# A change to a kernel

A Trainium2 kernel in Tile for eight cores. Each change is traced through the code before it is run; then its result is given, and at the end why.

## The inputs

From the reference program:

~~~python
kernel_name = 'mk_adj_ffn_d1_adj_256_592363'
~~~

The reference program's inputs, by name, type and shape, before any split over the cores:

~~~text
x: bfloat16 [2708, 256]
adj: bfloat16 [2708, 2708]
L0_gnn_gat_W: bfloat16 [3, 256, 256]
L0_gnn_gat_a: bfloat16 [3, 512, 1]
L0_gnn_edge_Wih: bfloat16 [768, 256]
L0_gnn_edge_Whh: bfloat16 [768, 256]
L0_gnn_edge_bih: bfloat16 [768]
L0_gnn_edge_bhh: bfloat16 [768]
L0_gnn_node_Wih: bfloat16 [768, 256]
L0_gnn_node_Whh: bfloat16 [768, 256]
L0_gnn_node_bih: bfloat16 [768]
L0_gnn_node_bhh: bfloat16 [768]
L0_ffn_Wr: bfloat16 [256, 8]
L0_ffn_br: bfloat16 [8]
L0_ffn_W1: bfloat16 [8, 256, 512]
L0_ffn_b1: bfloat16 [8, 512]
L0_ffn_W2: bfloat16 [8, 512, 256]
L0_ffn_b2: bfloat16 [8, 256]
L0_ffn_gamma: bfloat16 [256]
L0_ffn_beta: bfloat16 [256]
~~~

## The kernel

This version passes the check below.

~~~python
import contextlib
import ml_dtypes
import numpy as np
import concourse.bass as bass
from concourse import mybir
from concourse.alu_op_type import AluOpType as OP
from concourse.masks import make_identity
from concourse.mybir import ActivationFunctionType as AF
N, H, NH, F, E = 2708, 256, 3, 512, 8
R = 340
NB = 22
RT = [(0, 128), (128, 128), (256, 84)]
BIG = 1e30
GROUP = [list(range(8))]
f32, bf = mybir.dt.float32, mybir.dt.bfloat16
UNITS = [(t, i, 128, [(i, 128 * t, 0, 128)]) for t in range(2) for i in range(NH)]
UNITS += [(2, 3, 126, [(0, 256, 0, 84), (1, 256, 84, 42)]), (3, 4, 126, [(1, 298, 0, 42), (2, 256, 42, 84)])]
def cb(b):
    return 128 * b if b < 21 else N - 128
def input_shard_spec():
    return {}
def _consts():
    c = np.zeros((128, 5 * 128 + 168), np.float32)
    for u in UNITS:
        for i, r0, p0, n in u[3]:
            for row in (i, 6 + i):
                c[row, 128 * u[1] + p0 : 128 * u[1] + p0 + n] = 1.0
    for k, u in enumerate(UNITS[6:]):
        pat = c[:, 640 + 84 * k : 724 + 84 * k]
        pat[:] = 1.0
        for i, r0, p0, n in u[3]:
            for j in range(n):
                pat[p0 + j, r0 - 256 + j] = 0.0
    d = np.zeros((128, 128 + 7), np.float32)
    d[:, 0:128] = np.eye(128)
    for g in range(4):
        for i in range(3):
            for l in range(2):
                d[32 * g + 3 * l + i, 128 + i] = -1.0
                d[32 * g + 6 + 3 * l + i, 128 + 3 + i] = -1.0
        d[32 * g + 12, 128 + 6] = 1.0
    return c.astype(ml_dtypes.bfloat16), d
def kernel(tc, ins, outs):
    nc = tc.nc
    V, S, G, T, Y = nc.vector, nc.scalar, nc.gpsimd, nc.tensor, nc.sync
    x, adj, out = ins["x"], ins["adj"], outs[0]
    AXX = mybir.AxisListType.X
    pid = nc.partition_id()
    last = pid // 7
    def within(e, lo, hi):
        return nc.s_assert_within(e, lo, hi, skip_runtime_bounds_check_because="pid is below 8")
    start = [within(pid * R + 128 * t - last * 12, 0, N - RT[t][1]) for t in range(3)]
    start42 = within(pid * R + 298 - last * 12, 0, N - 42)
    lnst = [within(pid * 384 + 128 * t - last * (2688 + 128 * t - 2580), 0, N - 128) for t in range(3)]
    shift = within(12 - last * 12, 0, 12)
    cblob_d, cblobf_d = (nc.inline_tensor(c, name=f"cblob{k}") for k, c in enumerate(_consts()))
    with (
        contextlib.ExitStack() as stack,
        tc.sbuf_pool(name="w", bufs=1) as w,
        tc.sbuf_pool(name="ov", bufs=1) as ov,
        tc.sbuf_pool(name="tmp", bufs=2) as tmp,
        tc.psum_pool(name="ps", bufs=4) as ps,
        tc.psum_pool(name="pg", bufs=2) as pg,
        tc.psum_pool(name="pa", bufs=1) as pa,
    ):
        def bank(name, dt=f32):
            return ps.tile([128, 512 if dt == f32 else 1024], dt, name=name, tag="sc")
        ENG = mybir.EngineType
        stack.enter_context(tc.manual_schedule(engines={ENG.PE, ENG.Activation, ENG.DVE, ENG.Pool, ENG.SP}))
        X6 = w.tile([128, 6, H], bf, name="X6")
        G.memset(X6[:, 5, :], 0.0)
        gw = w.tile([128, NH, 2, H], bf, name="gw")
        S.dma_start(out=gw[:], in_=ins["L0_gnn_gat_W"][:, :, :].rearrange("i (h p) g -> p i h g", p=128))
        aq = w.tile([12, 128], bf, name="aq")
        S.dma_start(out=aq[:], in_=ins["L0_gnn_gat_a"][:, :, :].rearrange("i (q p) o -> (i q) (p o)", p=128))
        for t in range(3):
            Y.dma_start(out=X6[:, t, :], in_=x[bass.ds(lnst[t], 128), :])
        A_r = [w.tile([128, N], bf, name=f"A_r{t}") for t in range(3)]
        for t, (o, n) in enumerate(RT):
            Y.dma_start(out=A_r[t][0:n, :], in_=adj[bass.ds(start[t], n), :])
        cbl = w.tile([128, 808], bf, name="cbl")
        cblf = w.tile([128, 135], f32, name="cblf")
        Y.dma_start(out=cblf[:], in_=cblobf_d[:, :])
        Y.dma_start(out=cbl[:], in_=cblob_d[:, :])
        identf, comb = cblf[:, 0:128], cblf[:, 128:135]
        gsh = w.tile([96, 4, H], bf, name="gsh")
        for k, nm in enumerate(["edge_Wih", "edge_Whh", "node_Wih", "node_Whh"]):
            for g in range(3):
                Y.dma_start(out=gsh[32 * g : 32 * g + 32, k], in_=ins["L0_gnn_" + nm][bass.ds(within(pid * 32 + 256 * g, 0, 736), 32), :])
        for t, (o, n) in enumerate(RT):
            Y.dma_start(out=X6[0:n, 3 + t, :], in_=x[bass.ds(start[t], n), :])
        brow = w.tile([2, 2, 2, 512], bf, name="brow")
        for k in range(2):
            G.memset(brow[:, k, 1], 0.0)
        for k, g_ in enumerate(["edge", "node"]):
            bih, bhh = ins[f"L0_gnn_{g_}_bih"], ins[f"L0_gnn_{g_}_bhh"]
            for j, b_ in enumerate((bih, bhh)):
                Y.dma_start(out=brow[j : j + 1, k, 0, :], in_=b_[0:512].unsqueeze(0))
                Y.dma_start(out=brow[j : j + 1, k, 1, 256 * j : 256 * j + 256], in_=b_[512:768].unsqueeze(0))
        ident = w.tile([128, 128], bf, name="ident")
        make_identity(nc, ident[:])
        ones = w.tile([128, 128], bf, name="ones")
        G.memset(ones[:], 1.0)
        nhalf = w.tile([128, 4], f32, name="nhalf")
        G.memset(nhalf[:], -0.5)
        noti = w.tile([128, 128], bf, name="noti")
        V.tensor_scalar(out=noti[:], in0=ident[:], scalar1=-1.0, scalar2=1.0, op0=OP.mult, op1=OP.add)
        warm = w.tile([128, 1], f32, name="warm")
        S.activation(out=warm[:], in_=ones[:, 0:1], func=AF.Exp)
        zp = pg.tile([128, 512], f32, name="zp", tag="g")
        V.memset(zp[:], 0.0)
        esend = w.tile([12, 176 + 12 + R], f32, name="esend")
        vown = w.tile([128, 3, 26], bf, name="vown")
        dcol = w.tile([128, 3], f32, name="dcol")
        G.memset(vown[:, :, 12:13], 0.0)
        G.memset(vown[:, :, 25:26], 1.0)
        G.memset(dcol[:], 0.0)
        G.memset(esend[:], 0.0)
        mv = w.tile([128, 6, 2], f32, name="mv")
        rstd = w.tile([128, 6], f32, name="rstd")
        hh = w.tile([128, 6, H], bf, name="hh")
        def rsqrt(dst, src, p, k):
            G.tensor_scalar(out=dst, in0=src, scalar1=1e-5, scalar2=None, op0=OP.add)
            G.tensor_tensor(out=dst, in0=dst, in1=nhalf[0:p, 0:k], op=OP.pow)
        def layer_stats(src, mvs, rs, k):
            st6 = tmp.tile([128, k, 6], f32, name=f"st{k}")
            for t in range(k):
                V.bn_stats(out=st6[:, t], in_=src[:, t])
            for t in range(k):
                V.bn_aggr(out=mvs[:, t], in_=st6[:, t])
            rsqrt(rs, mvs[:, :, 1], 128, k)
        def norm_rows(t):
            V.tensor_scalar(out=hh[:, t], in0=X6[:, t], scalar1=mv[:, t, 0:1], scalar2=rstd[:, t : t + 1], op0=OP.subtract, op1=OP.mult)
        def gather(dst, src, pat):
            with tc.collective(replica_groups=GROUP, shared_outs=[dst], sems=1) as cc:
                inc = cc.remote_dma_broadcast_einops(dst, src, remote_sem=cc.sems[0], repeat=pat)
                cc.wait_inc(cc.sems[0], 16, acquire=[dst])
        A_T = w.tile([128, NB, R], bf, name="A_T")
        P_T = ov.tile([128, NB, R], bf, name="P_T", offset=0)
        M_T = ov.tile([128, NB, R], bf, name="M_T", offset=14976)
        dup = 128 - (N - 21 * 128)
        CH = ((0, 8), (8, 8), (16, 6))
        dj = w.tile([128, 128], bf, name="dj")
        def adj_diag(t):
            o, n = RT[t]
            dia = A_r[t][0:n, bass.ds(start[t], n)]
            V.tensor_tensor_reduce(out=dj[0:n, 0:n], in0=dia, in1=ident[0:n, 0:n], scale=1.0, scalar=0.0, op0=OP.mult, op1=OP.add, accum_out=dcol[0:n, t : t + 1])
            V.tensor_tensor(out=dia, in0=dia, in1=noti[0:n, 0:n], op=OP.mult)
        def adj_T(t, c):
            o, n = RT[t]
            b0, nb = CH[c]
            tp = bank("tpa", bf)
            tp3 = tp[:].rearrange("p (b c) -> p b c", b=8)
            for b in range(b0, b0 + nb):
                T.transpose(tp3[:, b - b0, 0:n], A_r[t][0:n, cb(b) : cb(b) + 128], ident[0:n, 0:n])
            dst = A_T[:, b0 : b0 + nb, o : o + n]
            (V.tensor_copy if c == 2 and t else S.copy)(dst, tp3[:, 0:nb, 0:n])
            if c == 2:
                G.memset(A_T[0:dup, 21, o : o + n], 0.0)
        def adj_masks(t, c, m_eng):
            o, n = RT[t]
            b0, nb = CH[c]
            src = A_T[:, b0 : b0 + nb, o : o + n]
            V.tensor_scalar(out=P_T[:, b0 : b0 + nb, o : o + n], in0=src, scalar1=0.0, scalar2=None, op0=OP.is_gt)
            m_eng.tensor_scalar(out=M_T[:, b0 : b0 + nb, o : o + n], in0=src, scalar1=0.0, scalar2=None, op0=OP.is_lt)
        def logits(cols, blocks=range(NB)):
            for m, Z_T in enumerate((P_T, M_T)):
                for b in blocks:
                    j = b % 4
                    T.matmul(zp[32 * j : 32 * j + 13, cols], lhsT=vb[:, b, 13 * m : 13 * m + 13], rhs=Z_T[:, b, cols], start=(m == 0 and b < 4), stop=(m == 1 and b + 4 >= NB), tile_position=(0, 32 * j))
        vall = w.tile([128, 8, 3, 26], bf, name="vall")
        hall = w.tile([128, 8, 3, H], bf, name="hall", tag="hall")
        vb = vall[:].rearrange("p s t k -> p (s t) k")
        hb = hall[:].rearrange("p s t k -> p (s t) k")
        L = ov.tile([12, 8, 182 + R], f32, name="L", offset=91264)
        if True:
            layer_stats(X6[:, 0:3], mv[:, 0:3], rstd[:, 0:3], 3)
            aqp = bank("aqp", bf)
            T.transpose(aqp[:, 0:12], aq[:], ident[0:12, 0:12])
            WT = ov.tile([128, NH, 2, 2, 128], bf, name="WT", offset=42240)
            wt_flat = WT[:].rearrange("p i a b c -> p (i a b c)")
            tpw = [bank(f"tpw{k}", bf) for k in range(2)]
            k = 0
            for i in range(NH):
                for a_ in range(2):
                    for b_ in range(2):
                        T.transpose(tpw[k // 6][:, 128 * (k % 6) : 128 * (k % 6) + 128], gw[:, i, b_, 128 * a_ : 128 * a_ + 128], ident[:])
                        k += 1
            aT = w.tile([128, 12], bf, name="aT")
            V.tensor_copy(aT[:], aqp[:, 0:12])
            S.copy(wt_flat[:, 0:768], tpw[0][:, 0:768])
            S.copy(wt_flat[:, 768:1536], tpw[1][:, 0:768])
            xtp = bank("xtp", bf)
            for t in range(3):
                for b_ in range(2):
                    T.transpose(xtp[:, 128 * (2 * t + b_) : 128 * (2 * t + b_) + 128], X6[:, t, 128 * b_ : 128 * b_ + 128], ident[:])
            xT = w.tile([128, 6, 128], bf, name="xT")
            S.copy(xT[:], xtp[:, 0:768].rearrange("p (k c) -> p k c", k=6))
            wap = bank("wap")
            for b_ in range(2):
                for i in range(NH):
                    for a_ in range(2):
                        T.matmul(wap[:, 6 * b_ + i : 6 * b_ + i + 4 : 3], lhsT=WT[:, i, a_, b_], rhs=aT[:, 4 * i + a_ : 4 * i + a_ + 3 : 2], start=(a_ == 0), stop=(a_ == 1))
            wahl = w.tile([128, 2, 12], bf, name="wahl")
            wap3 = wap[:, 0:12].rearrange("p (b k) -> p b k", b=2)
            V.tensor_copy(wahl[:, :, 0:6], wap3)
            V.tensor_tensor(out=wahl[:, :, 6:12], in0=wap3, in1=wahl[:, :, 0:6], op=OP.subtract)
            adj_diag(0)
            vp = bank("vp")
            for t in range(3):
                for b_ in range(2):
                    T.matmul(vp[:, 12 * t : 12 * t + 12], lhsT=xT[:, 2 * t + b_], rhs=wahl[:, b_], start=(b_ == 0), stop=(b_ == 1))
            for b_ in range(2):
                T.matmul(vp[:, 36:48], lhsT=ones[:], rhs=wahl[:, b_], start=(b_ == 0), stop=(b_ == 1))
            vp4 = vp[:, 0:48].rearrange("p (t h k) -> p t h k", t=4, h=2)
            vhi = w.tile([128, 4, 6], f32, name="vhi")
            V.tensor_copy(vhi[:], vp4[:, :, 0])
            vs4 = w.tile([128, 4, 6], f32, name="vs4")
            V.tensor_tensor(out=vs4[:], in0=vp4[:, :, 1], in1=vhi[:], op=OP.add)
            vf = w.tile([128, 3, 6], f32, name="vf")
            V.tensor_tensor(out=vf[:], in0=mv[:, 0:3, 0:1].broadcast_to([128, 3, 6]), in1=vs4[:, 3:4].broadcast_to([128, 3, 6]), op=OP.mult)
            V.tensor_tensor(out=vf[:], in0=vs4[:, 0:3], in1=vf[:], op=OP.subtract)
            V.tensor_tensor(out=vf[:], in0=vf[:], in1=rstd[:, 0:3].unsqueeze(2).broadcast_to([128, 3, 6]), op=OP.mult)
            vfp = vf[:].rearrange("p t (s i) -> p t s i", s=2)
            vo = vown[:, :, 0:12].rearrange("p t (s l i) -> p t s l i", s=2, l=2)
            V.tensor_copy(vo[:, :, :, 0], vfp)
            V.tensor_tensor(out=vo[:, :, :, 1], in0=vfp, in1=vo[:, :, :, 0], op=OP.subtract)
            V.tensor_copy(vown[:, :, 13:19], vown[:, :, 6:12])
            V.tensor_copy(vown[:, :, 19:25], vown[:, :, 0:6])
            hflat = hall[:].rearrange("p s t k -> p s (t k)")
            vflat = vall[:].rearrange("p s t k -> p s (t k)")
            adj_T(0, 0)
            adj_T(0, 1)
            adj_T(0, 2)
            for t in range(3):
                norm_rows(t)
            adj_diag(1)
            with tc.collective(replica_groups=GROUP, shared_outs=[vflat, hflat], sems=2) as cc:
                cc.remote_dma_broadcast_einops(vflat, vown[:].rearrange("p t k -> p (t k)"), remote_sem=cc.sems[0], repeat="R p f -> S p R f")
                cc.remote_dma_broadcast_einops(hflat, hh[:, 0:3].rearrange("p t k -> p (t k)"), remote_sem=cc.sems[1], repeat="R p f -> S p R f")
                cc.wait_inc(cc.sems[0], 16, acquire=[vflat])
                for c in range(3):
                    adj_masks(0, c, V)
                for c in range(3):
                    adj_T(1, c)
                adj_diag(2)
                for c in range(3):
                    adj_masks(1, c, V)
                for c in range(3):
                    adj_T(2, c)
                logits(slice(0, 256))
                for c in range(3):
                    adj_masks(2, c, V)
                logits(slice(256, R))
                cc.wait_inc(cc.sems[1], 16, acquire=[hflat])
            zs = w.tile([128, R], f32, name="zs")
            V.tensor_copy(zs[:], zp[:, 0:R])
            ez = bank("ez")
            ez3 = ez[:, 0:21].rearrange("p (t k) -> p t k", t=3)
            V.memset(ez[:, 14:21], 0.0)
            for t, (o, n) in enumerate(RT):
                T.matmul(ez3[0:n, t], lhsT=zs[:, o : o + n], rhs=comb, start=True, stop=True)
            nef = w.tile([128, 3, 6], f32, name="nef")
            z6 = w.tile([128, 3, 6], f32, name="z6")
            V.tensor_copy(z6[:], ez3[:, :, 0:6])
            V.scalar_tensor_tensor(out=nef[:], in0=z6[:], scalar=0.2, in1=z6[:], op0=OP.mult, op1=OP.min)
            ehl = w.tile([128, 3, 2, 6], bf, name="ehl")
            V.tensor_copy(ehl[:, :, 0], nef[:])
            V.tensor_tensor(out=ehl[:, :, 1], in0=nef[:], in1=ehl[:, :, 0], op=OP.subtract)
            etp, etf = bank("etp", bf), bank("etf")
            for t in range(3):
                T.transpose(etf[0:6, 128 * t : 128 * t + 128], nef[:, t], identf)
            for t in range(3):
                T.transpose(etp[0:12, 128 * t : 128 * t + 128], ehl[:, t].rearrange("p l i -> p (l i)"), ident[:])
            esf, esb = esend[0:6, 176:], esend[:, 0:176].bitcast(bf)
            V.tensor_copy(esf[:, bass.ds(shift, R)], etf[0:6, 0:R])
            V.tensor_copy(esb[:, bass.ds(shift, R)], etp[0:12, 0:R])
            gather(L[:], esend[:, 6:], "R p f -> S p R f")
        gT = ov.tile([128, 8, 4, 2, 3, 32], bf, name="gT", offset=78976)
        gTo = w.tile([128, 4, 2, 3, 32], bf, name="gTo")
        tpg = bank("tpg", bf)
        for k in range(4):
            for b_ in range(2):
                T.transpose(tpg[:, 96 * (2 * k + b_) : 96 * (2 * k + b_) + 96], gsh[:, k, 128 * b_ : 128 * b_ + 128], ident[0:96, 0:96])
        S.copy(gTo[:].rearrange("p k b g f -> p (k b g f)"), tpg[:, 0:768])
        gather(gT[:].rearrange("p s k b g f -> p s (k b g f)"), gTo[:].rearrange("p k b g f -> p (k b g f)"), "R p f -> S p R f")
        def gTv(k, b_, g0, g1):
            return gT[:, :, k, b_, g0:g1].rearrange("p s g f -> p g s f")
        hT = w.tile([128, 2, 3, 128], bf, name="hT")
        nsT = w.tile([128, 2, R], bf, name="nsT")
        def neighbour_sum(b_, evac):
            nsp = pa.tile([128, 512], f32, name=f"nsp{b_}", tag=["rz", "nn"][b_])
            for b in range(NB):
                T.matmul(nsp[:, 0:R], lhsT=hb[:, b, 128 * b_ : 128 * b_ + 128], rhs=A_T[:, b], start=(b == 0), stop=(b == NB - 1))
            evac(nsT[:, b_], nsp[:, 0:R])
        for t in range(2):
            V.tensor_scalar(out=A_r[t][:], in0=A_r[t][:], scalar1=0.0, scalar2=BIG, op0=OP.is_le, op1=OP.mult)
        layer_stats(X6[:, 3:6], mv[:, 3:6], rstd[:, 3:6], 3)
        Lf = L[0:6, :, 182:]
        ebs = [ov.tile([128, 8 * R], f32, name=f"eb{k}", offset=46336 + 10880 * k) for k in range(3)]
        Ld = tc.dram_tile([6, 8 * R], f32, name="Ld")
        Y.dma_start(out=Ld[:, :].rearrange("i (s c) -> i s c", s=8), in_=Lf)
        def e_load(s, dst):
            for i, r0, p0, m in next(u for u in UNITS if u[1] == s)[3]:
                Y.dma_start(out=dst[p0 : p0 + m], in_=Ld[i, :].partition_broadcast(m))
        def e_broadcast(s, dst):
            for k in range(8):
                eb = bank("eb")
                T.matmul(eb[:, 0:R], lhsT=cbl[0:12, 128 * s : 128 * s + 128], rhs=L[:, k, 0 : R // 2].bitcast(bf), start=True, stop=True)
                (V.tensor_copy if k % 2 and s == 0 else S.copy)(dst[:, R * k : R * k + R], eb[:, 0:R])
        e_load(2, ebs[2])
        Y.dma_start(out=A_r[2][84:126, :], in_=adj[bass.ds(start[2], 42), :])
        b1q = w.tile([32, 128], bf, name="b1q")
        Y.dma_start(out=b1q[:], in_=ins["L0_ffn_b1"][:, :].rearrange("e (q p) -> (e q) p", p=128))
        Wrb = w.tile([128, 2, E], bf, name="Wrb")
        Y.dma_start(out=Wrb[:], in_=ins["L0_ffn_Wr"][:, :].rearrange("(h p) e -> p h e", p=128))
        brb = w.tile([128, E], bf, name="brb")
        Y.dma_start(out=brb[:], in_=ins["L0_ffn_br"][:].partition_broadcast(128))
        gbb = w.tile([128, 2, H], bf, name="gbb")
        Y.dma_start(out=gbb[:, 0], in_=ins["L0_ffn_gamma"][:].partition_broadcast(128))
        Y.dma_start(out=gbb[:, 1], in_=ins["L0_ffn_beta"][:].partition_broadcast(128))
        rm_d = np.zeros((8, 128, 3), ml_dtypes.bfloat16)
        for r in range(8):
            for t, (o, n) in enumerate(RT):
                for p in range(n):
                    rm_d[r, p, t] = 0.0 if (r == 7 and o + p < 12) else 1.0
        rmt = nc.inline_tensor(rm_d, name="rowmask")
        rmf = w.tile([128, 3], bf, name="rmf")
        Y.dma_start(out=rmf[:], in_=rmt[bass.ds(pid, 1), :, :].squeeze(0))
        xe = w.tile([128, 3, H], f32, name="xe")
        x2 = ov.tile([128, 3, H], f32, name="x2", offset=96896)
        def gru_gates_h(k, t):
            o, n = RT[t]
            rz = pa.tile([128, 512], f32, name="rz", tag="rz")
            nn = pa.tile([128, 512], f32, name="nn", tag="nn")
            T.matmul(rz[0:n], lhsT=ones[0:2, 0:n], rhs=brow[:, k, 0], start=True, stop=False)
            T.matmul(nn[0:n], lhsT=ones[0:2, 0:n], rhs=brow[:, k, 1], start=True, stop=False)
            for b_ in range(2):
                T.matmul(rz[0:n], lhsT=hT[:, b_, t, 0:n], rhs=gTv(2 * k + 1, b_, 0, 2), start=False, stop=False)
                T.matmul(nn[0:n, 256:512], lhsT=hT[:, b_, t, 0:n], rhs=gTv(2 * k + 1, b_, 2, 3), start=False, stop=False)
            return rz, nn
        def gru_gates_x(k, t, inT, rz, nn):
            o, n = RT[t]
            for b_ in range(2):
                T.matmul(rz[0:n], lhsT=inT[:, b_, o : o + n], rhs=gTv(2 * k, b_, 0, 2), start=False, stop=(b_ == 1))
            for b_ in range(2):
                T.matmul(nn[0:n, 0:256], lhsT=inT[:, b_, o : o + n], rhs=gTv(2 * k, b_, 2, 3), start=False, stop=(b_ == 1))
        def gru_rz(k, t, rz):
            n = RT[t][1]
            th = tmp.tile([128, 512], bf, name="th")
            S.activation(out=th[0:n], in_=rz[0:n], func=AF.Tanh, scale=0.5)
            return th
        def gru_pre(k, t, th, nn):
            n = RT[t][1]
            u = tmp.tile([128, H], f32, name="u")
            V.scalar_tensor_tensor(out=u[0:n], in0=th[0:n, 0:256], scalar=1.0, in1=nn[0:n, 256:512], op0=OP.add, op1=OP.mult)
            V.scalar_tensor_tensor(out=u[0:n], in0=u[0:n], scalar=0.5, in1=nn[0:n, 0:256], op0=OP.mult, op1=OP.add)
            V.tensor_scalar(out=th[0:n, 256:512], in0=th[0:n, 256:512], scalar1=0.5, scalar2=0.5, op0=OP.mult, op1=OP.add)
            return u
        def gru_n(k, t, u):
            n = RT[t][1]
            nt = tmp.tile([128, H], bf, name="nt")
            S.activation(out=nt[0:n], in_=u[0:n], func=AF.Tanh)
            return nt
        def gru_mix(k, t, th, nt, eng):
            n = RT[t][1]
            dd = tmp.tile([128, H], bf, name="dd")
            eng.tensor_tensor(out=dd[0:n], in0=hh[0:n, 3 + t], in1=nt[0:n], op=OP.subtract)
            eng.tensor_tensor(out=dd[0:n], in0=dd[0:n], in1=th[0:n, 256:512], op=OP.mult)
            eng.tensor_tensor(out=dd[0:n], in0=dd[0:n], in1=nt[0:n], op=OP.add)
            return dd
        def gru_out(k, t, dd):
            n = RT[t][1]
            dst, base = ((xe, X6[0:n, 3 + t]), (x2, xe[0:n, t]))[k]
            V.scalar_tensor_tensor(out=dst[0:n, t], in0=dd[0:n], scalar=dcol[0:n, t : t + 1], in1=base, op0=OP.mult, op1=OP.add)
        class Cell:
            def __init__(self, k, t):
                self.k, self.t = k, t
            def gates_h(self):
                self.rz, self.nn = gru_gates_h(self.k, self.t)
            def gates_x(self):
                gru_gates_x(self.k, self.t, (nsT, esT)[self.k], self.rz, self.nn)
            def gates(self):
                self.gates_h()
                self.gates_x()
            def a1(self):
                self.th = gru_rz(self.k, self.t, self.rz)
            def d1(self):
                self.u = gru_pre(self.k, self.t, self.th, self.nn)
            def a2(self):
                self.nt = gru_n(self.k, self.t, self.u)
            def mix(self, eng=G):
                self.dd = gru_mix(self.k, self.t, self.th, self.nt, eng)
            def d2(self):
                gru_out(self.k, self.t, self.dd)
        mv2 = w.tile([128, 3, 2], f32, name="mv2")
        rs2 = w.tile([128, 3], f32, name="rs2")
        tf = xe
        tb = ov.tile([128, 3, H], bf, name="tb", offset=99968)
        tT = ov.tile([128, 2, 3, 128], bf, name="tT", offset=101504)
        rmb = w.tile([128, 3, 128], bf, name="rmb")
        def norm_stats(t):
            layer_stats(x2[:, t : t + 1], mv2[:, t : t + 1], rs2[:, t : t + 1], 1)
        def norm_apply(t, eng=G):
            V.tensor_scalar(out=tb[:, t], in0=x2[:, t], scalar1=mv2[:, t, 0:1], scalar2=rs2[:, t : t + 1], op0=OP.subtract, op1=OP.mult)
            eng.tensor_scalar(out=tf[:, t], in0=x2[:, t], scalar1=mv2[:, t, 0:1], scalar2=rs2[:, t : t + 1], op0=OP.subtract, op1=OP.mult)
        def norm_T(t):
            tp = bank("tpt", bf)
            for b_ in range(2):
                T.transpose(tp[:, 128 * b_ : 128 * b_ + 128], tb[:, t, 128 * b_ : 128 * b_ + 128], ident[:])
            S.copy(tT[:, :, t], tp[:, 0:256].rearrange("p (a c) -> p a c", a=2))
        GT = ov.tile([128, NH, 2, R], bf, name="GT", offset=104416)
        esT = ov.tile([128, 2, R], bf, name="esT", offset=103040)
        den = w.tile([128, 8], f32, name="den")
        iden = w.tile([128, 8], f32, name="iden")
        mcol = w.tile([128, 8], f32, name="mcol")
        scs = [ov.tile([128, N], f32, name=f"sc{k}", offset=10848 * k) for k in range(2)]
        Bts = [ov.tile([128, NB, 128], bf, name="Bt0", offset=21696), ov.tile([128, NB, 128], bf, name="Bt1", offset=91264)]
        ecs = [ov.tile([128, 6, 128], bf, name=f"ec{k}", offset=[27328, 42240][k]) for k in range(2)]
        def ttr(u, eb, k):
            at, s, n, parts = UNITS[u]
            V.tensor_tensor_reduce(out=scs[k % 2][0:n], in0=eb[0:n, 0:N], in1=A_r[at][0:n], scale=1.0, scalar=BIG / 10, op0=OP.add, op1=OP.min, accum_out=mcol[0:n, u : u + 1])
        def exps(u, k):
            n = UNITS[u][2]
            Et = tmp.tile([128, N], bf, name="Et")
            S.activation(out=Et[0:n], in_=scs[k % 2][0:n], func=AF.Exp, scale=-1.0, bias=mcol[0:n, u : u + 1], accum_out=den[0:n, u : u + 1])
            return Et
        def transposed(u, Et, k):
            at, s, n, parts = UNITS[u]
            tps = {}
            for c in (2, 0, 1):
                b0, nb = CH[c]
                tp = bank("tpe", bf)
                tp3 = tp[:].rearrange("p (b c) -> p b c", b=8)
                for b in range(b0, b0 + nb):
                    T.transpose(tp3[:, b - b0, 0:n], Et[0:n, cb(b) : cb(b) + 128], ident[0:n, 0:n])
                tps[c] = tp3
            return tps
        def weigh(u, tps, k, c, eng):
            at, s, n, parts = UNITS[u]
            b0, nb = CH[c]
            src = tps[c]
            if eng is G:
                S.copy(ecs[k % 2][:, 0:nb, 0:n], src[:, 0:nb, 0:n])
                src = ecs[k % 2]
            for i, r0, p0, m in parts:
                eng.tensor_tensor(out=Bts[k % 2][:, b0 : b0 + nb, p0 : p0 + m], in0=src[:, 0:nb, p0 : p0 + m], in1=A_T[:, b0 : b0 + nb, r0 : r0 + m], op=OP.mult)
        def inverse(u):
            n = UNITS[u][2]
            V.tensor_scalar(out=iden[0:n, u : u + 1], in0=den[0:n, u : u + 1], scalar1=1e-30, scalar2=None, op0=OP.max)
            V.reciprocal(iden[0:n, u : u + 1], iden[0:n, u : u + 1])
        def aggregate(u, k):
            n = UNITS[u][2]
            gp = pg.tile([128, H], f32, name="gp", tag="g")
            for b in range(NB):
                T.matmul(gp[0:n], lhsT=Bts[k % 2][:, b, 0:n], rhs=hb[:, b], start=(b == 0), stop=(b == NB - 1))
            return gp
        def normalise(u, gp):
            n = UNITS[u][2]
            gn = tmp.tile([128, H], bf, name="gn")
            S.activation(out=gn[0:n], in_=gp[0:n], func=AF.Copy, scale=iden[0:n, u : u + 1])
            return gn
        def flip(u, gn):
            at, s, n, parts = UNITS[u]
            gt = bank("gt", bf)
            for b_ in range(2):
                T.transpose(gt[:, 128 * b_ : 128 * b_ + n], gn[0:n, 128 * b_ : 128 * b_ + 128], ident[0:n, 0:n])
            gt3 = gt[:, 0:256].rearrange("p (a c) -> p a c", a=2)
            for i, r0, p0, m in parts:
                S.copy(GT[:, i, :, r0 : r0 + m], gt3[:, :, p0 : p0 + m])
        def edge_support(t):
            o, n = RT[t]
            ep = bank("ep")
            ep3 = ep[:, 0:256].rearrange("p (a c) -> p a c", a=2)
            for a_ in range(2):
                for i in range(NH):
                    for b_ in range(2):
                        T.matmul(ep3[:, a_, 0:n], lhsT=gw[:, i, b_, 128 * a_ : 128 * a_ + 128], rhs=GT[:, i, b_, o : o + n], start=(i + b_ == 0), stop=(i + b_ == 3))
            S.mul(esT[:, :, o : o + n], ep3[:, :, 0:n], 1.0 / NH)
        def mixed_mask(t):
            dia = A_r[t][0:126, bass.ds(start[2], 84)]
            k = t - 2
            V.tensor_tensor(out=dia, in0=dia, in1=cbl[0:126, 640 + 84 * k : 724 + 84 * k], op=OP.mult)
            V.tensor_scalar(out=A_r[t][0:126], in0=A_r[t][0:126], scalar1=0.0, scalar2=BIG, op0=OP.is_le, op1=OP.mult)
        def load_Y():
            A_Y = w.tile([128, N], bf, name="A_Y", tag="A_r0")
            Y.dma_start(out=A_Y[0:42, :], in_=adj[bass.ds(start42, 42), :])
            Y.dma_start(out=A_Y[42:126, :], in_=adj[bass.ds(start[2], 84), :])
            A_r.append(A_Y)
        def own_rows():
            tp = bank("tph", bf)
            for b_ in range(2):
                for t in range(3):
                    T.transpose(tp[:, 128 * (3 * b_ + t) : 128 * (3 * b_ + t) + 128], hh[:, 3 + t, 128 * b_ : 128 * b_ + 128], ident[:])
            S.copy(hT[:].rearrange("p a t c -> p (a t c)"), tp[:, 0:768])
        ce, cn = [Cell(0, t) for t in range(3)], [Cell(1, t) for t in range(3)]
        order = [(0, 0), (1, 1), (2, 2), (3, 0), (4, 1), (5, 2), (6, 0), (7, 1)]
        es = [lambda t=t: edge_support(t) for t in range(3)]
        pe = {0: [ce[0].gates], 1: [ce[1].gates], 2: [ce[2].gates], 4: [cn[0].gates], 7: [cn[1].gates]}
        act = {0: [ce[0].a1], 1: [ce[0].a2, ce[1].a1], 2: [ce[1].a2, ce[2].a1], 3: [ce[2].a2], 4: [cn[0].a1], 5: [cn[0].a2], 7: [cn[1].a1]}
        dve = {1: [ce[0].d1], 2: [ce[0].d2, ce[1].d1], 3: [ce[1].d2, ce[2].d1], 4: [ce[2].d2], 5: [cn[0].d1], 6: [cn[0].d2, lambda: norm_stats(0)], 7: [lambda: norm_apply(0)]}
        pool = {1: [ce[0].mix], 2: [ce[1].mix], 3: [ce[2].mix], 5: [cn[0].mix]}
        end = {3: [es[0]], 6: [es[1]], 7: [lambda: norm_T(0)]}
        def run(table, k):
            for f in table.get(k, []):
                f()
        def ttr_step(k):
            if k == 2:
                load_Y()
            if k == 4:
                e_load(3, ebs[0])
                mixed_mask(2)
            if k == 5:
                e_load(4, ebs[1])
            if k == 6:
                mixed_mask(3)
            ttr(order[k][0], ebs[order[k][1]], k)
        e_broadcast(0, ebs[0])
        neighbour_sum(0, S.copy)
        ttr_step(0)
        for t in range(3, 6):
            norm_rows(t)
        e_broadcast(1, ebs[1])
        Et = exps(0, 0)
        neighbour_sum(1, S.copy)
        ttr_step(1)
        own_rows()
        G.memset(x2[:, 2], 0.0)
        G.tensor_copy(rmb[:], rmf[:].unsqueeze(2).broadcast_to([128, 3, 128]))
        last = None
        for k, (u, _) in enumerate(order):
            tps = transposed(u, Et, k)
            if last:
                gn = normalise(last[0], last[1])
            weigh(u, tps, k, 2, G)
            if last:
                flip(last[0], gn)
            weigh(u, tps, k, 0, V)
            weigh(u, tps, k, 1, V)
            inverse(u)
            run(pe, k)
            if k < 7:
                Et = exps(order[k + 1][0], k + 1)
            if k < 6:
                ttr_step(k + 2)
            run(dve, k)
            run(act, k)
            run(pool, k)
            last = u, aggregate(u, k)
            run(end, k)
        gn = normalise(last[0], last[1])
        cn[1].d1()
        cn[1].a2()
        flip(last[0], gn)
        cn[2].gates_h()
        es[2]()
        cn[1].mix(V)
        cn[1].d2()
        norm_stats(1)
        cn[2].gates_x()
        cn[2].a1()
        norm_apply(1)
        norm_T(1)
        cn[2].d1()
        cn[2].a2()
        cn[2].mix(V)
        cn[2].d2()
        norm_stats(2)
        norm_apply(2)
        norm_T(2)
        W1 = ov.tile([128, E, 2, F], bf, name="W1", offset=29952)
        W2 = ov.tile([128, E, 4, H], bf, name="W2", offset=0)
        for e in range(E):
            Y.dma_start(out=W1[:, e], in_=ins["L0_ffn_W1"][e].rearrange("(h p) f -> p h f", p=128))
        for e in range(E):
            Y.dma_start(out=W2[:, e], in_=ins["L0_ffn_W2"][e].rearrange("(q p) d -> p q d", p=128))
        tpb = bank("tpb", bf)
        T.transpose(tpb[:, 0:32], b1q[:], ident[0:32, 0:32])
        b1T = w.tile([128, E, 4], f32, name="b1T")
        V.tensor_copy(b1T[:], tpb[:, 0:32].rearrange("p (e q) -> p e q", e=E))
        Wr = w.tile([128, 2, E], f32, name="Wr")
        V.tensor_copy(Wr[:], Wrb[:])
        late = ov.tile([128, 6144], bf, name="late", offset=58112)
        b2r = late[0:1, 4096:6144].rearrange("p (e d) -> p e d", e=E)
        Y.dma_start(out=b2r, in_=ins["L0_ffn_b2"][:, :].unsqueeze(0))
        csp = bank("csp")
        for b_ in range(2):
            for t in range(3):
                T.matmul(csp[:, 128 * b_ : 128 * b_ + 128], lhsT=tb[:, t, 128 * b_ : 128 * b_ + 128], rhs=rmb[:, t], start=(t == 0), stop=(t == 2))
        csb = ov.tile([128, 2, 128], f32, name="csb", offset=46336)
        V.tensor_copy(csb[:].rearrange("p a c -> p (a c)"), csp[:, 0:256])
        lgp = bank("lgp")
        for b_ in range(2):
            T.matmul(lgp[:, 0:E], lhsT=csb[:, b_], rhs=Wr[:, b_], start=(b_ == 0), stop=(b_ == 1))
        lgs = w.tile([128, E], f32, name="lgs")
        V.tensor_copy(lgs[:], lgp[:, 0:E])
        lga = w.tile([128, 8, E], f32, name="lga")
        gather(lga[:], lgs[:], "R p f -> S p R f")
        tTf = tT[:].rearrange("p a t c -> p a (t c)")
        rt = w.tile([128, 16, 8], f32, name="rt")
        V.tensor_reduce(out=rt[:, 0], in_=lga[:].rearrange("p s e -> p e s"), axis=AXX, op=OP.add)
        V.scalar_tensor_tensor(out=rt[:, 1], in0=rt[:, 0], scalar=1.0 / N, in1=brb[:], op0=OP.mult, op1=OP.add)
        def softmax8(dst, src, c):
            V.tensor_reduce(out=rt[:, 10, c : c + 1], in_=src, axis=AXX, op=OP.max, negate=True)
            S.activation(out=dst, in_=src, func=AF.Exp, bias=rt[:, 10, c : c + 1], accum_out=rt[:, 11, c : c + 1])
            V.reciprocal(rt[:, 12, c : c + 1], rt[:, 11, c : c + 1])
            V.tensor_scalar(out=dst, in0=dst, scalar1=rt[:, 12, c : c + 1], scalar2=None, op0=OP.mult)
        softmax8(rt[:, 2], rt[:, 1], 0)
        cap = float(np.ceil(N * 1.25 / E))
        V.tensor_scalar(out=rt[:, 3], in0=rt[:, 2], scalar1=float(N), scalar2=cap, op0=OP.mult, op1=OP.max)
        V.reciprocal(rt[:, 4], rt[:, 3])
        V.scalar_tensor_tensor(out=rt[:, 5], in0=rt[:, 4], scalar=cap, in1=rt[:, 2], op0=OP.mult, op1=OP.mult)
        softmax8(rt[:, 6], rt[:, 5], 1)
        S.activation(out=warm[:], in_=rt[:, 6, 0:1], func=AF.Gelu)
        V.max(rt[:, 7], rt[:, 6])
        ix = w.tile([128, 8], mybir.dt.uint32, name="ix")
        V.max_index(ix[:], rt[:, 7], rt[:, 6])
        wt = w.tile([128, 4], f32, name="wt")
        V.tensor_tensor(out=wt[:, 0:1], in0=rt[:, 7, 0:1], in1=rt[:, 7, 1:2], op=OP.subtract)
        S.activation(out=wt[:, 1:2], in_=wt[:, 0:1], func=AF.Tanh, scale=0.5)
        V.tensor_scalar(out=wt[:, 2:3], in0=wt[:, 1:2], scalar1=0.5, scalar2=0.5, op0=OP.mult, op1=OP.add)
        V.tensor_scalar(out=wt[:, 3:4], in0=wt[:, 1:2], scalar1=-0.5, scalar2=0.5, op0=OP.mult, op1=OP.add)
        W1s = late[:, 0:2048].rearrange("p (k h f) -> p k h f", k=2, h=2)
        W2s = late[:, 2048:4096].rearrange("p (k q d) -> p k q d", k=2, q=4)
        b1s = w.tile([128, 2, 4], f32, name="b1s")
        b2s = w.tile([1, 2, H], bf, name="b2s")
        for k in range(2):
            ev = V.value_load(ix[0:1, k : k + 1], min_val=0, max_val=E - 1)
            V.tensor_copy(W1s[:, k].unsqueeze(1), W1[:, bass.ds(ev, 1)])
            V.tensor_copy(b1s[:, k].unsqueeze(1), b1T[:, bass.ds(ev, 1)])
            V.tensor_scalar(out=W2s[:, k].unsqueeze(1), in0=W2[:, bass.ds(ev, 1)], scalar1=wt[:, 2 + k : 3 + k], scalar2=None, op0=OP.mult)
            V.tensor_scalar(out=b2s[:, k].unsqueeze(1), in0=b2r[:, bass.ds(ev, 1)], scalar1=wt[0:1, 2 + k : 3 + k], scalar2=None, op0=OP.mult)
        yps = [pa.tile([128, 512], f32, name="yp0", tag="rz"), pa.tile([128, 512], f32, name="yp1", tag="nn")]
        yp = [yps[0][:, 0:256], yps[1][:, 0:256], pg.tile([128, H], f32, name="yp2", tag="g")[:]]
        hid = ov.tile([128, 2, 4, 384], bf, name="hid", offset=47360)
        for t, (o, n) in enumerate(RT):
            for k in range(2):
                T.matmul(yp[t][0:n], lhsT=ones[0:1, 0:n], rhs=b2s[:, k], start=(k == 0), stop=False)
        for k in range(2):
            for q in range(4):
                hp = bank("hp")
                for b_ in range(2):
                    T.matmul(hp[:, 0:R], lhsT=W1s[:, k, b_, 128 * q : 128 * q + 128], rhs=tTf[:, b_, 0:R], start=(b_ == 0), stop=(b_ == 1))
                S.activation(out=hid[:, k, q, 0:R], in_=hp[:, 0:R], func=AF.Gelu, bias=b1s[:, k, q : q + 1])
                for t, (o, n) in enumerate(RT):
                    T.matmul(yp[t][0:n], lhsT=hid[:, k, q, o : o + n], rhs=W2s[:, k, q], start=False, stop=(k == 1 and q == 3))
        fin = ov.tile([128, 3, H], bf, name="fin", offset=53504)
        G.memset(fin[:, 2], 0.0)
        yt = ov.tile([128, 3, H], f32, name="yt", offset=55040)
        mv3 = w.tile([128, 3, 2], f32, name="mv3")
        rs3 = w.tile([128, 3], f32, name="rs3")
        for t, (o, n) in enumerate(RT):
            G.tensor_tensor(out=x2[0:n, t], in0=x2[0:n, t], in1=gbb[0:n, 1], op=OP.add)
        oall = w.tile([128, 8, 3, H], bf, name="oall", tag="hall")
        for t, (o, n) in enumerate(RT):
            V.tensor_tensor(out=yt[0:n, t], in0=yp[t][0:n], in1=tf[0:n, t], op=OP.add)
            st6 = tmp.tile([128, 6], f32, name="stn")
            V.bn_stats(out=st6[0:n], in_=yt[0:n, t])
            V.bn_aggr(out=mv3[0:n, t], in_=st6[0:n])
            rsqrt(rs3[0:n, t : t + 1], mv3[0:n, t, 1:2], n, 1)
            V.tensor_scalar(out=yt[0:n, t], in0=yt[0:n, t], scalar1=mv3[0:n, t, 0:1], scalar2=rs3[0:n, t : t + 1], op0=OP.subtract, op1=OP.mult)
            V.tensor_tensor(out=yt[0:n, t], in0=yt[0:n, t], in1=gbb[0:n, 0], op=OP.mult)
            V.tensor_tensor(out=fin[0:n, t], in0=yt[0:n, t], in1=x2[0:n, t], op=OP.add)
        gather(oall[:].rearrange("p s t k -> p s (t k)"), fin[:].rearrange("p t k -> p (t k)"), "R p f -> S p R f")
        body = out[0 : 7 * R, :].rearrange("(s r) d -> r s d", r=R)
        for t, (o, n) in enumerate(RT):
            Y.dma_start(out=body[o : o + n], in_=oall[0:n, 0:7, t])
            skip = 12 if t == 0 else 0
            base = N - R + o
            S.dma_start(out=out[base + skip : base + n, :], in_=oall[skip:n, 7, t])
~~~

## The check

Each version is built for the chip and then run in the instruction-level simulator with its race detector on. The run must end, and the outputs must be finite and agree with the reference within bounds. A version can fail by a data race, a semaphore race, a deadlock, NaN or inf, wrong values, a read of memory that it has not written, or a refusal by the build. The simulator fills memory that was never written with NaN and refuses most reads of bytes that still belong to an earlier tile. Tile gives a tile its slot at its first write; tiles of one tag take their slots in the order in which the code first writes them, while other ready work may be reordered; a deadlock over slots is found when the kernel is built. The race detector takes semaphore waits and drains, with what follows from them, as order. Queue order serves between TensorE's matmuls and transposes, except in the row-tile case below; on another engine it does not order a compute instruction's write after an earlier compute instruction's read, whatever the distance. It also counts as data races, when nothing orders them, two engines on one PSUM bank and 32-partition quadrant, reads included; two matmuls from different row tiles of one tiling mode into one bank and quadrant; and two Pool instructions in which different Q7 cores both read or both write the same 16 partitions, the cores being counted from each operand's start partition. A wait on an engine's compute instruction covers its earlier compute instructions. Most reads of SBUF or PSUM bytes last written under another tensor's name are refused, padding included.

## Change 1, to the kernel above

~~~diff
--- before.py
+++ after.py
@@ -288,11 +288,14 @@
             return gT[:, :, k, b_, g0:g1].rearrange("p s g f -> p g s f")
         hT = w.tile([128, 2, 3, 128], bf, name="hT")
         nsT = w.tile([128, 2, R], bf, name="nsT")
-        def neighbour_sum(b_, evac):
-            nsp = pa.tile([128, 512], f32, name=f"nsp{b_}", tag=["rz", "nn"][b_])
-            for b in range(NB):
-                T.matmul(nsp[:, 0:R], lhsT=hb[:, b, 128 * b_ : 128 * b_ + 128], rhs=A_T[:, b], start=(b == 0), stop=(b == NB - 1))
-            evac(nsT[:, b_], nsp[:, 0:R])
+        nsp = {}
+        def neighbour_sum(b_, blocks):
+            if b_ not in nsp:
+                nsp[b_] = pa.tile([128, 512], f32, name=f"nsp{b_}", tag=["rz", "nn"][b_])
+            for b in blocks:
+                T.matmul(nsp[b_][:, 0:R], lhsT=hb[:, b, 128 * b_ : 128 * b_ + 128], rhs=A_T[:, b], start=(b == 0), stop=(b == NB - 1))
+            if b == NB - 1:
+                S.copy(nsT[:, b_], nsp[b_][:, 0:R])
         for t in range(2):
             V.tensor_scalar(out=A_r[t][:], in0=A_r[t][:], scalar1=0.0, scalar2=BIG, op0=OP.is_le, op1=OP.mult)
         layer_stats(X6[:, 3:6], mv[:, 3:6], rstd[:, 3:6], 3)
@@ -303,12 +306,18 @@
         def e_load(s, dst):
             for i, r0, p0, m in next(u for u in UNITS if u[1] == s)[3]:
                 Y.dma_start(out=dst[p0 : p0 + m], in_=Ld[i, :].partition_broadcast(m))
-        def e_broadcast(s, dst):
-            for k in range(8):
+        def e_broadcast(s, dst, ks=range(8)):
+            for k in ks:
                 eb = bank("eb")
                 T.matmul(eb[:, 0:R], lhsT=cbl[0:12, 128 * s : 128 * s + 128], rhs=L[:, k, 0 : R // 2].bitcast(bf), start=True, stop=True)
                 (V.tensor_copy if k % 2 and s == 0 else S.copy)(dst[:, R * k : R * k + R], eb[:, 0:R])
         e_load(2, ebs[2])
+        W1 = ov.tile([128, E, 2, F], bf, name="W1", offset=29952)
+        W2 = [None, None]
+        def load_W2(j):
+            W2[j] = ov.tile([128, E, 2, H], bf, name=f"W2{j}", offset=[68096, 0][j])
+            for e in range(0, E, 2):
+                Y.dma_start(out=W2[j][:, e : e + 2], in_=ins["L0_ffn_W2"][e : e + 2, 256 * j : 256 * j + 256].rearrange("e (q p) d -> p e q d", p=128))
         Y.dma_start(out=A_r[2][84:126, :], in_=adj[bass.ds(start[2], 42), :])
         b1q = w.tile([32, 128], bf, name="b1q")
         Y.dma_start(out=b1q[:], in_=ins["L0_ffn_b1"][:, :].rearrange("e (q p) -> (e q) p", p=128))
@@ -327,6 +336,8 @@
         rmt = nc.inline_tensor(rm_d, name="rowmask")
         rmf = w.tile([128, 3], bf, name="rmf")
         Y.dma_start(out=rmf[:], in_=rmt[bass.ds(pid, 1), :, :].squeeze(0))
+        for e in range(0, E, 2):
+            Y.dma_start(out=W1[:, e : e + 2], in_=ins["L0_ffn_W1"][e : e + 2].rearrange("e (h p) f -> p e h f", p=128))
         xe = w.tile([128, 3, H], f32, name="xe")
         x2 = ov.tile([128, 3, H], f32, name="x2", offset=96896)
         def gru_gates_h(k, t):
@@ -496,10 +507,11 @@
         ce, cn = [Cell(0, t) for t in range(3)], [Cell(1, t) for t in range(3)]
         order = [(0, 0), (1, 1), (2, 2), (3, 0), (4, 1), (5, 2), (6, 0), (7, 1)]
         es = [lambda t=t: edge_support(t) for t in range(3)]
-        pe = {0: [ce[0].gates], 1: [ce[1].gates], 2: [ce[2].gates], 4: [cn[0].gates], 7: [cn[1].gates]}
-        act = {0: [ce[0].a1], 1: [ce[0].a2, ce[1].a1], 2: [ce[1].a2, ce[2].a1], 3: [ce[2].a2], 4: [cn[0].a1], 5: [cn[0].a2], 7: [cn[1].a1]}
-        dve = {1: [ce[0].d1], 2: [ce[0].d2, ce[1].d1], 3: [ce[1].d2, ce[2].d1], 4: [ce[2].d2], 5: [cn[0].d1], 6: [cn[0].d2, lambda: norm_stats(0)], 7: [lambda: norm_apply(0)]}
-        pool = {1: [ce[0].mix], 2: [ce[1].mix], 3: [ce[2].mix], 5: [cn[0].mix]}
+        pe = {0: [lambda: neighbour_sum(1, range(NB))], 1: [ce[0].gates], 2: [ce[1].gates], 3: [ce[2].gates], 4: [cn[0].gates], 7: [cn[1].gates]}
+        top = {2: [ce[0].d1], 3: [ce[0].d2, ce[1].d1], 4: [ce[1].d2, ce[2].d1], 5: [ce[2].d2, cn[0].d1], 6: [cn[0].d2, lambda: norm_stats(0)], 7: [lambda: norm_apply(0)]}
+        act = {2: [ce[0].a2], 3: [ce[1].a2], 4: [ce[2].a2], 5: [cn[0].a2]}
+        pool = {2: [ce[0].mix], 3: [ce[1].mix], 4: [ce[2].mix], 5: [cn[0].mix]}
+        post = {1: [ce[0].a1], 2: [ce[1].a1], 3: [ce[2].a1], 4: [cn[0].a1], 7: [cn[1].a1]}
         end = {3: [es[0]], 6: [es[1]], 7: [lambda: norm_T(0)]}
         def run(table, k):
             for f in table.get(k, []):
@@ -516,37 +528,44 @@
                 mixed_mask(3)
             ttr(order[k][0], ebs[order[k][1]], k)
         e_broadcast(0, ebs[0])
-        neighbour_sum(0, S.copy)
+        e_broadcast(1, ebs[1], range(0, 4))
+        neighbour_sum(0, range(0, 11))
+        e_broadcast(1, ebs[1], range(4, 8))
         ttr_step(0)
+        Et = exps(0, 0)
         for t in range(3, 6):
             norm_rows(t)
-        e_broadcast(1, ebs[1])
-        Et = exps(0, 0)
-        neighbour_sum(1, S.copy)
+        neighbour_sum(0, range(11, NB))
         ttr_step(1)
-        own_rows()
         G.memset(x2[:, 2], 0.0)
         G.tensor_copy(rmb[:], rmf[:].unsqueeze(2).broadcast_to([128, 3, 128]))
         last = None
         for k, (u, _) in enumerate(order):
+            run(top, k)
             tps = transposed(u, Et, k)
             if last:
                 gn = normalise(last[0], last[1])
             weigh(u, tps, k, 2, G)
+            run(act, k)
+            run(pool, k)
             if last:
                 flip(last[0], gn)
             weigh(u, tps, k, 0, V)
             weigh(u, tps, k, 1, V)
             inverse(u)
+            if k == 0:
+                own_rows()
             run(pe, k)
             if k < 7:
                 Et = exps(order[k + 1][0], k + 1)
             if k < 6:
                 ttr_step(k + 2)
-            run(dve, k)
-            run(act, k)
-            run(pool, k)
+            if k == 4:
+                load_W2(0)
+            if k == 6:
+                load_W2(1)
             last = u, aggregate(u, k)
+            run(post, k)
             run(end, k)
         gn = normalise(last[0], last[1])
         cn[1].d1()
@@ -568,20 +587,15 @@
         norm_stats(2)
         norm_apply(2)
         norm_T(2)
-        W1 = ov.tile([128, E, 2, F], bf, name="W1", offset=29952)
-        W2 = ov.tile([128, E, 4, H], bf, name="W2", offset=0)
-        for e in range(E):
-            Y.dma_start(out=W1[:, e], in_=ins["L0_ffn_W1"][e].rearrange("(h p) f -> p h f", p=128))
-        for e in range(E):
-            Y.dma_start(out=W2[:, e], in_=ins["L0_ffn_W2"][e].rearrange("(q p) d -> p q d", p=128))
         tpb = bank("tpb", bf)
         T.transpose(tpb[:, 0:32], b1q[:], ident[0:32, 0:32])
         b1T = w.tile([128, E, 4], f32, name="b1T")
         V.tensor_copy(b1T[:], tpb[:, 0:32].rearrange("p (e q) -> p e q", e=E))
         Wr = w.tile([128, 2, E], f32, name="Wr")
         V.tensor_copy(Wr[:], Wrb[:])
-        late = ov.tile([128, 6144], bf, name="late", offset=58112)
-        b2r = late[0:1, 4096:6144].rearrange("p (e d) -> p e d", e=E)
+        late = ov.tile([128, 4096], bf, name="late", offset=58112)
+        b2t = ov.tile([1, E * H], bf, name="b2t", offset=8192)
+        b2r = b2t[:].rearrange("p (e d) -> p e d", e=E)
         Y.dma_start(out=b2r, in_=ins["L0_ffn_b2"][:, :].unsqueeze(0))
         csp = bank("csp")
         for b_ in range(2):
@@ -628,7 +642,8 @@
             ev = V.value_load(ix[0:1, k : k + 1], min_val=0, max_val=E - 1)
             V.tensor_copy(W1s[:, k].unsqueeze(1), W1[:, bass.ds(ev, 1)])
             V.tensor_copy(b1s[:, k].unsqueeze(1), b1T[:, bass.ds(ev, 1)])
-            V.tensor_scalar(out=W2s[:, k].unsqueeze(1), in0=W2[:, bass.ds(ev, 1)], scalar1=wt[:, 2 + k : 3 + k], scalar2=None, op0=OP.mult)
+            for j in range(2):
+                V.tensor_scalar(out=W2s[:, k, 2 * j : 2 * j + 2].unsqueeze(1), in0=W2[j][:, bass.ds(ev, 1)], scalar1=wt[:, 2 + k : 3 + k], scalar2=None, op0=OP.mult)
             V.tensor_scalar(out=b2s[:, k].unsqueeze(1), in0=b2r[:, bass.ds(ev, 1)], scalar1=wt[0:1, 2 + k : 3 + k], scalar2=None, op0=OP.mult)
         yps = [pa.tile([128, 512], f32, name="yp0", tag="rz"), pa.tile([128, 512], f32, name="yp1", tag="nn")]
         yp = [yps[0][:, 0:256], yps[1][:, 0:256], pg.tile([128, H], f32, name="yp2", tag="g")[:]]
~~~

### Trace

1. Hunks, in order.
   - `neighbour_sum` takes `blocks`, and its PSUM tile is kept in dict `nsp` (tags `rz`, `nn`, pool `pa`, one buffer each).
   - `e_broadcast` takes `ks`.
   - `W1` moves up to just after `e_load(2, ebs[2])`. `W2` becomes two tiles [128, 8, 2, 256] at offsets 68096 and 0, loaded by `load_W2`.
   - The `W1` DMAs move up to after `rmf`, two experts each.
   - Tables `pe`, `act`, `pool` shift by a trip. `top` replaces `dve`, and `post` is new.
   - The prologue interleaves broadcasts with neighbour sums. The loop runs `top`, `act`, `pool`, `post` at new places, `own_rows` at k=0, `load_W2(0)` at k=4 and `load_W2(1)` at k=6.
   - The late `W1`/`W2` loads go. `late` shrinks to 4096 columns, and `b2t` is new at offset 8192.
   - The `W2s` scaling becomes two writes per expert.

2. Byte map of `ov`, per partition.
   - `P_T` 0–14960, `M_T` 14976–29936.
   - `scs` 0–10832 and 10848–21680. `Bt0` 21696–27328, `Bt1` 91264–96896.
   - `ecs` at `[27328, 42240][k]`, each 6·128·2 = 1536: 27328–28864 and 42240–43776.
   - `WT` 42240–45312. `ebs` 46336–57216, 57216–68096, 68096–78976. `gT` 78976–91264, `L` 91264–107968.
   - `W1` 29952 + 8·2·512·2 = 29952–46336.
   - `W2[0]` 68096–76288, `W2[1]` 0–8192, `b2t` 8192–12288, `late` 58112–66304.

3. `neighbour_sum`. For b_=0 the calls are `range(0, 11)` and `range(11, NB)`. Block 0 carries start=True, and block 21 carries stop and triggers the copy to `nsT`. Between the halves, `e_broadcast(1, ebs[1], range(4, 8))` writes `sc` banks, not the `rz` bank. The PSUM page says `first_mm` clears bits only in the bank it writes, so the open group keeps its partial sum. For b_=1 all 22 blocks run at k=0. Sound.

4. Does any gate read `nsT` or `hT` too early? `own_rows` and `neighbour_sum(1, ...)` are traced at k=0, and `ce[0].gates` at k=1. Both halves of `nsT` and `hT` are written by then.

5. Could the single-buffered `rz`/`nn` tags lock? For `ce[0]`: gates at k=1, `a1` in `post` k=1 (last reader of `rz`), `d1` in `top` k=2 (last reader of `nn`), then `ce[1].gates` in `pe` k=2. The middle trip repeats this: `ce[2].gates` at k=3, `d1` in `top` 4, `cn[0].gates` at k=4. `cn[0].d1` is in `top` 5, and `cn[1].gates` comes at k=7. Each tile is finished before the next is first written.

6. Does `esT` exist for `cn[0]`? `es[0]` runs in `end` 3 and needs `GT` rows from units 0, 1 and 2, flipped in trips 1, 2 and 3. `cn[0].gates` follows at k=4. The order holds.

7. `load_W2(0)` at k=4 takes 68096–76288, inside `ebs[2]`. Readers of `ebs[2]` are `ttr` for order entries 2 and 5, traced at k=0 and k=3, so it is dead by k=4. `load_W2(1)` takes 0–8192, inside `scs[0]`. Its last users are `ttr_step(6)` at k=4 and `exps` of entry 6 at k=5, so it is dead by k=6. `b2t` is first written after the loop, when both `scs` are done, and starts where `W2[1]` ends.

8. `W2[j]` contents: source rows 256j to 256j+255, q of 0 or 1, land in `W2s[:, k, 2 * j : 2 * j + 2]`, so chunk 2j+q gets row 128(2j+q)+p, as in the single tile. Correct values.

9. `W1`, the moved load. Its DMAs are traced before `e_broadcast(0, ...)` and the unit loop. Its bytes 29952–46336 start past `M_T` (29936) and cover `WT` (42240–45312), whose last readers are the `wap` matmuls much earlier. The front is free at first write. But does anything else use that range while `W1` lives?

10. `ecs[1]` is 42240–43776, and its definition line is not in the diff. Offset into `W1`: 42240 − 29952 = 12288 = 6·2048, so it lies on the first 1536 bytes of expert 6. `weigh(u, tps, k, 2, G)` at k=1 does `S.copy(ecs[k % 2][:, 0:nb, 0:n], ...)` with k % 2 = 1, and again at k = 3, 5, 7. For k=0 the target is `ecs[0]`, 27328–28864, clear of `W1`.

11. Life of `W1`: first write in the moved DMAs, last reads in `V.tensor_copy(W1s[:, k].unsqueeze(1), W1[:, bass.ds(ev, 1)])` after routing. So `W1` spans every use of `ecs[1]`. In the earlier version `W1` was first written after the loop, after the last read of `ecs[1]` at k=7, so the overlay was a sequential reuse. Now the two lives overlap.

12. What follows? A tile takes its place at its first write, and that place must have been released by the previous owner after all its accessors. The first write of `ecs[1]` (ScalarE copy, k=1) must wait for the release of `W1`, which must wait for the `W1[:, bass.ds(ev, 1)]` copies on VectorE. `ev` comes from `ix`, from `rt`, from the gathered logits, from `tb`, from `x2`. `x2` needs the edge supports, which need unit 1's `Bts[1]` product, whose chunk 2 reads `ecs[1]`. The cycle is ecs[1] write → W1 release → expert read → router → unit 1 → ecs[1] write. ScalarE and VectorE also hold the k=1 work ahead of the router on their own manual queues.

13. Could it show differently? If the explicit offsets carried no ownership, the k=1 copy would overwrite expert 6, and the later dynamic read of `W1`, if it picked expert 6, would touch bytes last written under `ec1`, refused in the run. That would be the second form. Since places are assigned and released when the kernel is built, the cycle comes first.

14. Weighing. The shifted tables, split sums and `W2` halves close. The moved `W1` load does not: it shares 1536 bytes with `ecs[1]`, and both are live together on every schedule. The forecast is a slot deadlock found at the build, with a refused read of another tile's bytes as the lesser alternative.

Verdict before the run: it deadlocks (chance of passing: 4 in 100).

### Result

The version deadlocked.

~~~text
concourse.bass_interp.DeadlockException: Deadlock detected!
Tile ec1_583 (needed by I-784, InstTensorCopy from kernel.py::455) is waiting for a slot of tag 'offset=42240 bytes=1536 bufs=1 align_bytes=32' of pool 'ov' (bufs=1); live tiles on the bytes of that tag's free slots: W1_549.
If tiles on the same bytes must be live at the same time, give one of them other bytes, for example with offset= or a larger ring window.
Core 0, ins I-785, InstTensorTensor from kernel.py::458 deadlocked waiting for instruction I-784, InstTensorCopy from kernel.py::455 to complete in instruction I-785
Core 0, ins I-789, InstTensorCopy from kernel.py::481 deadlocked waiting for instruction I-784, InstTensorCopy from kernel.py::455 to start in instruction I-789
Core 0, ins I-807, InstActivation from kernel.py::437 deadlocked waiting for instruction I-789, InstTensorCopy from kernel.py::481 to start in instruction I-807
Core 0, ins I-826, InstMatmult from kernel.py::467 deadlocked waiting for instruction I-785, InstTensorTensor from kernel.py::458 to complete in instruction I-826
Core 0, ins I-827, InstMatmult from kernel.py::467 deadlocked waiting for instruction I-785, InstTensorTensor from kernel.py::458 to complete in instruction I-827
Core 0, ins I-827, InstMatmult from kernel.py::467 deadlocked waiting for instruction I-826, InstMatmult from kernel.py::467 to start in instruction I-827
Core 0, ins I-828, InstMatmult from kernel.py::467 deadlocked waiting for instruction I-827, InstMatmult from kernel.py::467 to start in instruction I-828
Core 0, ins I-829, InstMatmult from kernel.py::467 deadlocked waiting for instruction I-828, InstMat
~~~

## Trying a fix

Steps 10 to 12 found this fault: `ec1_583`, offset 42240, 1536 bytes, needed by I-784, waits for `W1_549`, live on those bytes. The repair must give `ecs[1]` other bytes. 101504 suits: exactly 1536 bytes, free after `L`, until `tT` starts in `end` 7.

~~~diff
--- before.py
+++ after.py
@@ -428,5 +428,5 @@
         scs = [ov.tile([128, N], f32, name=f"sc{k}", offset=10848 * k) for k in range(2)]
         Bts = [ov.tile([128, NB, 128], bf, name="Bt0", offset=21696), ov.tile([128, NB, 128], bf, name="Bt1", offset=91264)]
-        ecs = [ov.tile([128, 6, 128], bf, name=f"ec{k}", offset=[27328, 42240][k]) for k in range(2)]
+        ecs = [ov.tile([128, 6, 128], bf, name=f"ec{k}", offset=[27328, 101504][k]) for k in range(2)]
         def ttr(u, eb, k):
             at, s, n, parts = UNITS[u]
~~~

`ecs[1]` now covers 101504–103040, between `tb` and `esT`, so `W1` shares no bytes with it. `L` is last read before the loop. `tT` is first written by `norm_T(0)`, after the product of k=7 that reads `ecs[1]`, and that wait closes no cycle. The pool grows by nothing. The remaining risk is a second fault in the shifted tables or the early `W2` halves; their slots and lives appear to close. Chance of passing: 85 in 100.

The patched version was refused by the build.

~~~text
ValueError: Unable to balance aps with more than 3 dims for APs W20_1094 and L0_ffn_W2 with shapes [128, 4, 1, 256] and [128, 2, 2, 256]; aps [[4096, 128], [256, 4], [1, 1], [1, 256]] and [[256, 128], [131072, 2], [32768, 2], [1, 256]]
Generated at kernel.py:320
ant_traceback:   File "test.py", line 543, in test_kernel
_ret = kernel(tc, ins, outs)
File "kernel.py", line 564, in kernel
load_W2(0)
File "kernel.py", line 320, in load_W2
Y.dma_start(out=W2[j][:, e : e + 2], in_=ins["L0_ffn_W2"][e : e + 2, 256 * j : 256 * j + 256].rearrange("e (q p) d -> p e q d", p=128))
I-1095:  SP DMACopy wait:S[DVE_88]>=103 wait:S[DMAHW4_88]>=96 out=[sym_ap(W20_1094)] in=[sym_ap(L0_ffn_W2)] queue=qSPDynamicHW mode=Copy oob_is_err=True cce_op=AluOpType.bypass single_packet=False ant_dge_precooked=False  update:S[DMAHW4_88]+=16 layer=timed_kernel
~~~

### A second try, on top of the first

The run shows that the first fault is gone and that it hid another. The build now refuses the DMA of `load_W2(0)`: "Unable to balance aps with more than 3 dims". The source slice is [128, 2, 2, 256] with steps 256, 131072, 32768, 1. Two q of 32768 span 65536, half an expert, because the change takes only 256 of its 512 rows; so e and q do not merge, and four dims remain. The tile side does merge, to [4096, 128], [256, 4], [1, 256]. The change's `load_W2`, which pairs experts, set it off. A repair must leave three dims: one expert per DMA gives p, q, d. The paired `W1` load does not have the slip: it takes whole experts, and its step of 131072 is two h of 65536, so e and h merge.

~~~diff
--- before.py
+++ after.py
@@ -317,6 +317,6 @@
         def load_W2(j):
             W2[j] = ov.tile([128, E, 2, H], bf, name=f"W2{j}", offset=[68096, 0][j])
-            for e in range(0, E, 2):
-                Y.dma_start(out=W2[j][:, e : e + 2], in_=ins["L0_ffn_W2"][e : e + 2, 256 * j : 256 * j + 256].rearrange("e (q p) d -> p e q d", p=128))
+            for e in range(E):
+                Y.dma_start(out=W2[j][:, e], in_=ins["L0_ffn_W2"][e, 256 * j : 256 * j + 256].rearrange("(q p) d -> p q d", p=128))
         Y.dma_start(out=A_r[2][84:126, :], in_=adj[bass.ds(start[2], 42), :])
         b1q = w.tile([32, 128], bf, name="b1q")
~~~

Each DMA now has the dims p, q, d on both sides, 128 by 2 by 256, the form in which the passing kernel loaded an expert, with half its rows. The same rows reach the same bytes, so the values and slots stay. There are 16 `W2` DMAs in place of 8, each ordered before the expert copies by its completion. A fault hidden until now, in the run itself, is the remaining risk. Chance of passing: 86 in 100.

The patched version passed the check.

The pass confirms the cure: `ec1` and `W1` share no bytes, and `load_W2` builds; the patched version was not run on a chip. The paired `W1` load passed unchanged. Given up is only the pairing of experts in `load_W2`, which now issues 16 DMAs for 8. That load could instead be split by q; `ec1` could lie past `GT`, which ends at 108496, from 108512, the next multiple of the 32 bytes that the message gives as alignment, if the pool may grow. The first try says that the repair must give `ecs[1]` other bytes; that is too strict, since `W1` could be loaded after the loop again. No run tested the moved hunks one by one.

## Why change 1 failed

The check's text says that a tile gets its slot at its first write, and the message shows that tiles placed on shared bytes wait for each other. In the passing kernel `W1` was first written after the loop, when `ec1` had had its last read, so the overlap was harmless. In change 1 the first write of `ec1` waits for the last read of `W1`, and that read needs, through the router, data that pass through `ec1` (step 12).

The second fault has its own rule, from the build's refusal: once dims that step evenly are merged, a DMA may keep at most three on a side.

On a chip. The build stops while the instructions are being ordered, so no program exists and nothing reaches a chip.

The trace in hindsight. The forecast was right. Steps 9 to 12 decided it, and the first message bears them out. The sum in step 10 holds: one expert takes 2·512·2 = 2048 bytes, and 12288 is the start of expert 6. The sizes in step 2 also recompute.

Step 1 is too broad in "Tables `pe`, `act`, `pool` shift by a trip": only the `ce` entries shift, while the `cn` entries keep their trips (`cn[0].gates` at 4, `cn[1].gates` at 7, `cn[0].a2` and `cn[0].mix` at 5), and the `a1` calls leave `act` for `post`. The forecast does not rest on it.

The result settles the doubt in step 13: explicit offsets do carry ownership, and the build stops first. Step 8 has the row mapping right but did not count the dims of the DMA in `load_W2`. Step 14 is therefore too broad in saying that the `W2` halves close: their bytes and lives do, but their DMAs do not build. The trace missed that second fault, and the deadlock hid it until the first try.

The patched version passes with the shifted tables, the split sums, the two `W2` tiles at their offsets and the early paired `W1` load, in agreement with steps 3 to 7 and 9.

To carry over. When a load into an explicitly placed tile is moved earlier, list every tile whose bytes lie in its range and check that each one's last use can come before the new first write, or that its first write can wait for the moved tile's release, because nothing the moved tile's last use needs depends on that write. When the load is also regrouped, count the dims that each side of the DMA keeps after merging: a partial slice of each expert stops the expert dim from merging with the next.
